# A change to a kernel

A Trainium2 kernel in Tile for eight cores. Each change is traced through the code before it is run; then its result is given, and at the end why.

## The inputs

From the reference program:

~~~python
kernel_name = 'mk_flamingo_gated_d1_seqx_r4_1cbab5'
~~~

The reference program's inputs, by name, type and shape, before any split over the cores:

~~~text
x: bfloat16 [2, 1024, 256]
ctx_1024: bfloat16 [2, 64, 256]
g_xattn: bfloat16 [1]
g_ffn: bfloat16 [1]
L0_xattn_Wq: bfloat16 [256, 1024]
L0_xattn_Wk: bfloat16 [256, 1024]
L0_xattn_Wv: bfloat16 [256, 1024]
L0_xattn_Wo: bfloat16 [1024, 256]
L0_xattn_bo: bfloat16 [256]
L0_ffn_gate_w: bfloat16 [256, 8]
L0_ffn_w1: bfloat16 [8, 256, 1024]
L0_ffn_b1: bfloat16 [8, 1024]
L0_ffn_w2: bfloat16 [8, 1024, 256]
L0_ffn_b2: bfloat16 [8, 256]
~~~

## The kernel

This version passes the check below.

~~~python
from concourse import mybir
import concourse.bass as bass
from concourse.masks import make_identity
BF = mybir.dt.bfloat16
F32 = mybir.dt.float32
U32 = mybir.dt.uint32
AF = mybir.ActivationFunctionType
ALU = mybir.AluOpType
AX = mybir.AxisListType
WF = 768
def input_shard_spec():
    return {"x": ("core_a", ("core_b", "hbm"), None), "ctx_1024": ("core_a", None, None)}
def kernel(tc, ins, outs):
    nc = tc.nc
    V, S, P, T = nc.vector, nc.scalar, nc.gpsimd, nc.tensor
    pid = V.partition_id()
    with (
        tc.sbuf_pool(name="sb", bufs=1) as sb,
        tc.psum_pool(name="ps", bufs=8) as ps,
        nc.allow_low_precision(reason="bf16 probabilities and residual"),
        tc.manual_schedule(),
    ):
        n_ps = [0]
        def bank(dt=F32):
            n_ps[0] += 1
            return ps.tile([128, 512 if dt == F32 else 1024], dt, tag="bank", name=f"bank{n_ps[0]}")
        def tile(shape, dt, name):
            return sb.tile(shape, dt, name=name)
        xt = tile([128, 2, 256], BF, "xt")
        xsrc = ins["x"].rearrange("o (t p) d -> p (o t) d", p=128)
        ctx = tile([64, 256], BF, "ctx")
        wq = tile([128, 2, 1024], BF, "wq")
        wk = tile([128, 2, 1024], BF, "wk")
        wv = tile([128, 2, 1024], BF, "wv")
        wo = tile([128, 8, 256], BF, "wo")
        qsrc = ins["L0_xattn_Wq"].rearrange("(c p) f -> p c f", p=128)
        nc.sync.dma_start(out=xt[:, 0, :], in_=xsrc[:, 0, :])
        S.dma_start(out=xt[:, 1, :], in_=xsrc[:, 1, :])
        nc.sync.dma_start(out=ctx[:], in_=ins["ctx_1024"].rearrange("o k d -> (o k) d"))
        nc.sync.dma_start(out=wk[:], in_=ins["L0_xattn_Wk"].rearrange("(c p) f -> p c f", p=128))
        S.dma_start(out=wq[:, :, 0:512], in_=qsrc[:, :, 0:512])
        nc.sync.dma_start(out=wq[:, :, 512:1024], in_=qsrc[:, :, 512:1024])
        nc.sync.dma_start(out=wv[:], in_=ins["L0_xattn_Wv"].rearrange("(c p) f -> p c f", p=128))
        nc.sync.dma_start(out=wo[:], in_=ins["L0_xattn_Wo"].rearrange("(c p) f -> p c f", p=128))
        gx = tile([128, 2], BF, "gx")
        nc.sync.dma_start(out=gx[:, 0:1], in_=ins["g_xattn"][:].unsqueeze(0).broadcast_to([128, 1]))
        nc.sync.dma_start(out=gx[:, 1:2], in_=ins["g_ffn"][:].unsqueeze(0).broadcast_to([128, 1]))
        bo = tile([1, 256], BF, "bo")
        nc.sync.dma_start(out=bo[:], in_=ins["L0_xattn_bo"][:].unsqueeze(0))
        gate = tile([128, 2, 8], BF, "gate")
        nc.sync.dma_start(out=gate[:], in_=ins["L0_ffn_gate_w"].rearrange("(c p) e -> p c e", p=128))
        b1r = tile([64, 128], BF, "b1r")
        nc.sync.dma_start(out=b1r[:], in_=ins["L0_ffn_b1"].rearrange("e (j p) -> (e j) p", p=128))
        b2 = tile([1, 8 * 256], BF, "b2")
        nc.sync.dma_start(out=b2[:], in_=ins["L0_ffn_b2"][:].flatten().unsqueeze(0))
        w1p = tile([128, 8, 2, WF], BF, "w1p")
        for e in range(8):
            nc.sync.dma_start(
                out=w1p[:, e], in_=ins["L0_ffn_w1"][e].rearrange("(c p) f -> p c f", p=128)[:, :, 0:WF]
            )
        warm = tile([128, 512], BF, "warm")
        V.memset(warm[:], 0.0)
        ones = tile([1, 128], BF, "ones")
        V.memset(ones[:], 1.0)
        onesf = tile([1, 128], F32, "onesf")
        V.memset(onesf[:], 1.0)
        eps = tile([128, 1], F32, "eps")
        V.memset(eps[:], 1e-5)
        ind2 = tile([128, 2], BF, "ind2")
        V.memset(ind2[:], 0.0)
        V.memset(ind2[0:64, 0:1], 1.0)
        V.memset(ind2[64:128, 1:2], 1.0)
        onesq = tile([128, 128], BF, "onesq")
        V.memset(onesq[:], 1.0 / 256.0)
        nmx = tile([128, 2, 128], BF, "nmx")
        V.memset(nmx[:], 0.0)
        rcx = tile([128, 2, 128], BF, "rcx")
        V.memset(rcx[:], 0.0)
        ident = tile([128, 128], BF, "ident")
        make_identity(nc, ident[:])
        ktb = tile([128, 8, 128], BF, "ktb")
        P.memset(ktb[:], 0.0)
        epad = tile([128, 16, 64], BF, "epad")
        P.tensor_copy(epad[:], ident[:, 0:16].unsqueeze(2).broadcast_to([128, 16, 64]))
        vtb = tile([128, 8, 128], BF, "vtb")
        P.memset(vtb[:], 0.0)
        epad2 = epad[:].rearrange("p (j h) k -> p j (h k)", h=2)
        S.preload_act_table_set("natural_log_exp_and_others")
        def dummies(n):
            w = bank()
            for _ in range(n):
                T.matmul(w[:], lhsT=warm[:, 0:128], rhs=warm[:], start=True, stop=True)
        dummies(6)
        st1 = tile([128, 2, 6], F32, "st1")
        mv1 = tile([128, 2, 2], F32, "mv1")
        ln1 = tile([128, 2], F32, "ln1")
        rs1 = tile([128, 2], F32, "rs1")
        xn = tile([128, 2, 256], BF, "xn")
        xnT = tile([128, 2, 256], BF, "xnT")
        for t in range(2):
            V.bn_stats(out=st1[:, t, :], in_=xt[:, t, :])
            V.bn_aggr(out=mv1[:, t, :], in_=st1[:, t, :])
            S.activation(out=ln1[:, t : t + 1], in_=mv1[:, t, 1:2], func=AF.Ln, bias=eps[:])
            S.activation(out=rs1[:, t : t + 1], in_=ln1[:, t : t + 1], func=AF.Exp, scale=-0.5)
        ctxT = tile([128, 2, 64], BF, "ctxT")
        tp = bank(BF)
        for c in range(2):
            T.transpose(tp[:, c * 64 : (c + 1) * 64], ctx[:, c * 128 : (c + 1) * 128], ident[0:64, 0:64])
        S.copy(ctxT[:].rearrange("p c k -> p (c k)"), tp[:, 0:128])
        dummies(3)
        for t in range(2):
            V.tensor_scalar(
                xn[:, t, :], xt[:, t, :], mv1[:, t, 0:1], rs1[:, t : t + 1], op0=ALU.subtract, op1=ALU.mult
            )
        for t in range(2):
            tp = bank(BF)
            for c in range(2):
                T.transpose(tp[:, c * 128 : (c + 1) * 128], xn[:, t, c * 128 : (c + 1) * 128], ident[:])
            V.tensor_copy(xnT[:, :, t * 128 : (t + 1) * 128], tp[:, 0:256].rearrange("p (c k) -> p c k", c=2))
        def ctx_proj(w):
            b = bank()
            for j in range(8):
                for c in range(2):
                    T.matmul(
                        b[:, j * 64 : (j + 1) * 64],
                        lhsT=w[:, c, j * 128 : (j + 1) * 128],
                        rhs=ctxT[:, c, :],
                        start=(c == 0),
                        stop=(c == 1),
                    )
            return b[:].rearrange("p (j k) -> p j k", j=8)
        kb = ctx_proj(wk)
        S.mul(ktb[0:64, :, 0:64], kb[0:64], 0.125)
        V.tensor_scalar(ktb[64:128, :, 64:128], kb[64:128], 0.125, None, op0=ALU.mult)
        qT = tile([128, 8, 256], BF, "qT")
        for g in range(4):
            b = bank()
            for jj in range(2):
                j = 2 * g + jj
                for c in range(2):
                    T.matmul(
                        b[:, jj * 256 : (jj + 1) * 256],
                        lhsT=wq[:, c, j * 128 : (j + 1) * 128],
                        rhs=xnT[:, c, :],
                        start=(c == 0),
                        stop=(c == 1),
                    )
            dst = qT[:, 2 * g : 2 * g + 2, :].rearrange("p j k -> p (j k)")
            if g % 2 == 1:
                V.tensor_copy(dst, b[:])
            else:
                S.copy(dst, b[:])
        def tok(t):
            return slice(t * 128, (t + 1) * 128)
        for t in range(2):
            for hf in range(2):
                b = bank()
                for jj in range(4):
                    j = hf * 4 + jj
                    T.matmul(b[:, jj * 128 : (jj + 1) * 128], lhsT=qT[:, j, tok(t)], rhs=ktb[:, j, :], start=True, stop=True)
                V.tensor_reduce(
                    out=nmx[:, t, hf * 8 : hf * 8 + 8],
                    in_=b[:].rearrange("p (h k) -> p h k", h=8),
                    axis=AX.X,
                    op=ALU.max,
                    negate=True,
                )
            if t == 0:
                vb = ctx_proj(wv)
                S.copy(vtb[0:64, :, 0:64], vb[0:64])
                S.copy(vtb[64:128, :, 64:128], vb[64:128])
        nmT = tile([128, 2, 128], BF, "nmT")
        et = tile([128, 2, 8, 128], BF, "et")
        vwo = tile([128, 8, 256], BF, "vwo")
        def vwo_group(g):
            b = bank()
            for jj in range(2):
                j = 2 * g + jj
                T.matmul(b[:, jj * 256 : (jj + 1) * 256], lhsT=vtb[:, j, :], rhs=wo[:, j, :], start=True, stop=True)
            S.copy(vwo[:, 2 * g : 2 * g + 2, :].rearrange("p j k -> p (j k)"), b[:])
        vwo_group(0)
        vwo_group(1)
        for t in range(2):
            tp = bank(BF)
            T.transpose(tp[:, 0:128], nmx[:, t, :], ident[:])
            S.copy(nmT[:, t, :], tp[:, 0:128])
            for hf in range(2):
                b = bank()
                for jj in range(4):
                    j = hf * 4 + jj
                    o = b[:, jj * 128 : (jj + 1) * 128]
                    T.matmul(o, lhsT=ktb[:, j, :], rhs=qT[:, j, tok(t)], start=True, stop=False)
                    T.matmul(o, lhsT=epad2[:, j, :], rhs=nmT[:, t, :], start=False, stop=True)
                S.activation(
                    out=et[:, t, hf * 4 : hf * 4 + 4, :].rearrange("p j k -> p (j k)"), in_=b[:], func=AF.Exp
                )
        vwo_group(2)
        vwo_group(3)
        g2 = tile([128, 2], F32, "g2")
        tg = tile([128, 2], F32, "tg")
        P.tensor_scalar(g2[:], gx[:], 2.0, 80.0, op0=ALU.mult, op1=ALU.min)
        S.activation(out=g2[:], in_=g2[:], func=AF.Exp)
        V.tensor_scalar(g2[:], g2[:], 1.0, None, op0=ALU.add)
        V.reciprocal(tg[:], g2[:])
        V.tensor_scalar(tg[:], tg[:], -2.0, 1.0, op0=ALU.mult, op1=ALU.add)
        pT = tile([128, 2, 8, 128], BF, "pT")
        rT = tile([128, 2, 128], BF, "rT")
        xb = tile([128, 2, 256], BF, "xb")
        tgbo = tile([128, 256], F32, "tgbo")
        x2 = tile([128, 2, 256], BF, "x2")
        st2 = tile([128, 2, 6], F32, "st2")
        mv2 = tile([128, 2, 2], F32, "mv2")
        ln2 = tile([128, 2], F32, "ln2")
        rs2 = tile([128, 2], F32, "rs2")
        rsb = tile([128, 2], BF, "rsb")
        obank = []
        for t in range(2):
            sm = bank()
            for j in range(8):
                T.matmul(sm[:, 2 * j : 2 * j + 2], lhsT=et[:, t, j, :], rhs=ind2[:], start=True, stop=True)
            V.reciprocal(rcx[:, t, 0:16], sm[:, 0:16])
            tp = bank(BF)
            T.transpose(tp[:, 0:128], rcx[:, t, :], ident[:])
            V.tensor_copy(rT[:, t, :], tp[:, 0:128])
            for hf in range(2):
                b = bank()
                for jj in range(4):
                    j = hf * 4 + jj
                    T.matmul(b[:, jj * 128 : (jj + 1) * 128], lhsT=epad2[:, j, :], rhs=rT[:, t, :], start=True, stop=True)
                js = slice(hf * 4, hf * 4 + 4)
                V.tensor_tensor(
                    pT[:, t, js, :].rearrange("p j k -> p (j k)"),
                    et[:, t, js, :].rearrange("p j k -> p (j k)"),
                    b[:],
                    op=ALU.mult,
                )
            if t == 0:
                bb = bank()
                T.matmul(bb[:, 0:256], lhsT=ones[:], rhs=bo[:], start=True, stop=True)
                S.mul(tgbo[:], bb[:, 0:256], tg[:, 0:1])
                P.tensor_tensor(
                    xb[:], xt[:], tgbo[:].unsqueeze(1).broadcast_to([128, 2, 256]), op=ALU.add
                )
            o = bank()
            for j in range(8):
                T.matmul(o[:, 0:256], lhsT=pT[:, t, j, :], rhs=vwo[:, j, :], start=(j == 0), stop=(j == 7))
            obank.append(o)
        for t in range(2):
            V.scalar_tensor_tensor(x2[:, t, :], obank[t][:, 0:256], tg[:, 0:1], xb[:, t, :], op0=ALU.mult, op1=ALU.add)
            V.bn_stats(out=st2[:, t, :], in_=x2[:, t, :])
            V.bn_aggr(out=mv2[:, t, :], in_=st2[:, t, :])
            S.activation(out=ln2[:, t : t + 1], in_=mv2[:, t, 1:2], func=AF.Ln, bias=eps[:])
            S.activation(out=rsb[:, t : t + 1], in_=ln2[:, t : t + 1], func=AF.Exp, scale=-0.5)
            S.activation(out=rs2[:, t : t + 1], in_=ln2[:, t : t + 1], func=AF.Exp, scale=-0.5)
        S.preload_act_table(AF.Gelu)
        gb = bank()
        for c in range(2):
            T.matmul(gb[:, 0:8], lhsT=onesq[:], rhs=gate[:, c, :], start=(c == 0), stop=(c == 1))
        gatec = tile([128, 2, 8], F32, "gatec")
        V.tensor_tensor(gatec[:], gate[:], gb[:, 0:8].unsqueeze(1).broadcast_to([128, 2, 8]), op=ALU.subtract)
        P.tensor_scalar(gatec[:], gatec[:], 1.0 / 1024.0, None, op0=ALU.mult)
        tp1 = bank(BF)
        T.transpose(tp1[:, 0:64], b1r[:], ident[0:64, 0:64])
        b1T = tile([128, 64], F32, "b1T")
        S.copy(b1T[:], tp1[:, 0:64])
        x2n = tile([128, 2, 256], BF, "x2n")
        x2nT = tile([128, 2, 256], BF, "x2nT")
        def ln2_apply(t):
            V.tensor_scalar(
                x2n[:, t, :], x2[:, t, :], mv2[:, t, 0:1], rs2[:, t : t + 1], op0=ALU.subtract, op1=ALU.mult
            )
        def x2n_transpose(t):
            tp = bank(BF)
            for c in range(2):
                T.transpose(tp[:, c * 128 : (c + 1) * 128], x2n[:, t, c * 128 : (c + 1) * 128], ident[:])
            V.tensor_copy(x2nT[:, :, tok(t)], tp[:, 0:256].rearrange("p (c k) -> p c k", c=2))
        ln2_apply(0)
        cs = bank()
        for c in range(2):
            for t in range(2):
                T.matmul(
                    cs[:, c : c + 1], lhsT=x2[:, t, c * 128 : (c + 1) * 128], rhs=rsb[:, t : t + 1], start=(t == 0), stop=(t == 1)
                )
        cssb = tile([128, 2], F32, "cssb")
        V.tensor_copy(cssb[:], cs[:, 0:2])
        lg = bank()
        for c in range(2):
            T.matmul(lg[0:1, 0:8], lhsT=cssb[:, c : c + 1], rhs=gatec[:, c, :], start=(c == 0), stop=(c == 1))
        lgsb = tile([1, 8], F32, "lgsb")
        V.tensor_copy(lgsb[:], lg[0:1, 0:8])
        lallx = tile([1, 12, 8], F32, "lall")
        lall = lallx[:, 0:8, :]
        b2b = tile([128, 8, 256], BF, "b2b")
        with tc.collective(replica_groups=[list(range(8))], shared_outs=[lall], sems=1) as cc:
            (recv,) = cc.sems
            inc = cc.remote_dma_broadcast_einops(lall, lgsb[:], remote_sem=recv, repeat="R p f -> S p R f")
            ln2_apply(1)
            x2n_transpose(0)
            x2n_transpose(1)
            for q in range(4):
                b = bank()
                T.matmul(b[:], lhsT=ones[:], rhs=b2[:, q * 512 : (q + 1) * 512], start=True, stop=True)
                S.copy(b2b[:, 2 * q : 2 * q + 2, :].rearrange("p e f -> p (e f)"), b[:])
            dummies(4)
            cc.wait_inc(recv, inc, acquire=[lall])
        logit = tile([1, 8], F32, "logit")
        boff = (pid >> 2) * 32
        V.tensor_reduce(
            out=logit[:],
            in_=lallx[:].rearrange("p r e -> p (r e)")[:, bass.ds(boff, 32)].rearrange("p (r e) -> p e r", r=4),
            axis=AX.X,
            op=ALU.add,
        )
        top = tile([1, 8], F32, "top")
        V.max(top[:], logit[:])
        idx = tile([1, 8], U32, "idx")
        V.max_index(idx[:], top[:], logit[:])
        def load_idx(eng, k):
            return eng.value_load(idx[0:1, k : k + 1], min_val=0, max_val=7)
        w1r = tile([128, 2, 2, 1024 - WF], BF, "w1r")
        w2s = tile([128, 2, 8, 256], BF, "w2s")
        es = [load_idx(nc.sync, k) for k in range(2)]
        for k in range(2):
            nc.sync.dma_start(
                out=w1r[:, k],
                in_=ins["L0_ffn_w1"][bass.ds(es[k], 1)].rearrange("o (c p) f -> p (o c) f", p=128)[:, :, WF:1024],
            )
        for k in range(2):
            nc.sync.dma_start(
                out=w2s[:, k], in_=ins["L0_ffn_w2"][bass.ds(es[k], 1)].rearrange("o (c p) f -> p (o c) f", p=128)
            )
        b1s = tile([128, 2, 8], F32, "b1s")
        ev = []
        for k in range(2):
            ev.append(load_idx(V, k))
            V.tensor_copy(b1s[:, k, :], b1T[:, bass.ds(ev[k] * 8, 8)])
        d = tile([1, 1], F32, "d")
        V.tensor_sub(d[:], top[:, 0:1], top[:, 1:2])
        th = tile([1, 1], F32, "th")
        S.activation(out=th[:], in_=d[:], func=AF.Tanh, scale=0.5)
        cw1 = tile([1, 2], F32, "cw1")
        V.tensor_scalar(cw1[:, 0:1], th[:], 0.5, 0.5, op0=ALU.mult, op1=ALU.add)
        V.tensor_scalar(cw1[:, 1:2], th[:], -0.5, 0.5, op0=ALU.mult, op1=ALU.add)
        hT = tile([128, 2, 8, 256], BF, "hT")
        ep = []
        cw = tile([128, 2], F32, "cw")
        x2b = tile([128, 2, 256], F32, "x2b")
        def ffn1(k, g):
            b = bank()
            for jj in range(2):
                j = 2 * g + jj
                for c in range(2):
                    if j * 128 < WF:
                        w = w1p[:, bass.ds(ep[k], 1), c, j * 128 : (j + 1) * 128].rearrange("p o f -> p (o f)")
                    else:
                        w = w1r[:, k, c, j * 128 - WF : (j + 1) * 128 - WF]
                    T.matmul(b[:, jj * 256 : (jj + 1) * 256], lhsT=w, rhs=x2nT[:, c, :], start=(c == 0), stop=(c == 1))
            for jj in range(2):
                j = 2 * g + jj
                S.activation(
                    out=hT[:, k, j, :], in_=b[:, jj * 256 : (jj + 1) * 256], func=AF.Gelu, bias=b1s[:, k, j : j + 1]
                )
        for k in range(2):
            ep.append(load_idx(T, k))
            for g in range(3):
                ffn1(k, g)
            if k == 0:
                cb = bank()
                T.matmul(cb[:, 0:2], lhsT=onesf[:], rhs=cw1[:], start=True, stop=True)
                V.tensor_scalar(cw[:], cb[:, 0:2], tg[:, 1:2], None, op0=ALU.mult)
                for t in range(2):
                    for kk in range(2):
                        V.scalar_tensor_tensor(
                            x2b[:, t, :],
                            b2b[:, bass.ds(ev[kk], 1), :].rearrange("p o f -> p (o f)"),
                            cw[:, kk : kk + 1],
                            x2[:, t, :] if kk == 0 else x2b[:, t, :],
                            op0=ALU.mult,
                            op1=ALU.add,
                        )
        for k in range(2):
            ffn1(k, 3)
        acc = tile([128, 2, 256], F32, "acc")
        y = tile([128, 2, 256], BF, "y")
        for k in range(2):
            for t in range(2):
                b = bank()
                for j in range(8):
                    T.matmul(b[:, 0:256], lhsT=hT[:, k, j, tok(t)], rhs=w2s[:, k, j, :], start=(j == 0), stop=(j == 7))
                src = x2b if k == 0 else acc
                dst = acc if k == 0 else y
                V.scalar_tensor_tensor(
                    dst[:, t, :], b[:, 0:256], cw[:, k : k + 1], src[:, t, :], op0=ALU.mult, op1=ALU.add
                )
        osrc = outs[0].rearrange("b (r t p) d -> p (b r) t d", p=128, t=2)
        for t in range(2):
            yall = tile([128, 8, 256], BF, f"yall{t}")
            with tc.collective(replica_groups=[list(range(8))], shared_outs=[yall[:]], sems=1) as cc:
                (recv,) = cc.sems
                inc = cc.remote_dma_broadcast_einops(yall[:], y[:, t, :], remote_sem=recv, repeat="R p f -> S p R f")
                cc.wait_inc(recv, inc, acquire=[yall[:]])
            nc.sync.dma_start(out=osrc[:, :, t, :], in_=yall[:])
~~~

## The check

Each version is built for the chip and then run in the instruction-level simulator with its race detector on. The run must end, and the outputs must be finite and agree with the reference within bounds. A version can fail by a data race, a semaphore race, a deadlock, NaN or inf, wrong values, a read of memory that it has not written, or a refusal by the build. The simulator fills memory that was never written with NaN and refuses most reads of bytes that still belong to an earlier tile. Tile gives a tile its slot at its first write; tiles of one tag take their slots in the order in which the code first writes them, while other ready work may be reordered; a deadlock over slots is found when the kernel is built.

## Change 1, to the kernel above

~~~diff
--- before.py
+++ after.py
@@ -1,5 +1,7 @@
+from contextlib import ExitStack
 from concourse import mybir
 import concourse.bass as bass
+from concourse.libnrt import CoreAddress, get_dma_mask_from_physical, logical_to_physical_core_id
 from concourse.masks import make_identity
 BF = mybir.dt.bfloat16
 F32 = mybir.dt.float32
@@ -19,6 +21,7 @@
         tc.psum_pool(name="ps", bufs=8) as ps,
         nc.allow_low_precision(reason="bf16 probabilities and residual"),
         tc.manual_schedule(),
+        ExitStack() as stack,
     ):
         n_ps = [0]
         def bank(dt=F32):
@@ -27,26 +30,24 @@
         def tile(shape, dt, name):
             return sb.tile(shape, dt, name=name)
         xt = tile([128, 2, 256], BF, "xt")
-        xsrc = ins["x"].rearrange("o (t p) d -> p (o t) d", p=128)
         ctx = tile([64, 256], BF, "ctx")
         wq = tile([128, 2, 1024], BF, "wq")
         wk = tile([128, 2, 1024], BF, "wk")
         wv = tile([128, 2, 1024], BF, "wv")
         wo = tile([128, 8, 256], BF, "wo")
         qsrc = ins["L0_xattn_Wq"].rearrange("(c p) f -> p c f", p=128)
-        nc.sync.dma_start(out=xt[:, 0, :], in_=xsrc[:, 0, :])
-        S.dma_start(out=xt[:, 1, :], in_=xsrc[:, 1, :])
-        nc.sync.dma_start(out=ctx[:], in_=ins["ctx_1024"].rearrange("o k d -> (o k) d"))
+        nc.sync.dma_start(out=xt[:], in_=ins["x"].rearrange("o (t p) d -> p (o t) d", p=128))
+        S.dma_start(out=ctx[:], in_=ins["ctx_1024"].rearrange("o k d -> (o k) d"))
         nc.sync.dma_start(out=wk[:], in_=ins["L0_xattn_Wk"].rearrange("(c p) f -> p c f", p=128))
-        S.dma_start(out=wq[:, :, 0:512], in_=qsrc[:, :, 0:512])
+        nc.sync.dma_start(out=wq[:, :, 0:512], in_=qsrc[:, :, 0:512])
         nc.sync.dma_start(out=wq[:, :, 512:1024], in_=qsrc[:, :, 512:1024])
         nc.sync.dma_start(out=wv[:], in_=ins["L0_xattn_Wv"].rearrange("(c p) f -> p c f", p=128))
         nc.sync.dma_start(out=wo[:], in_=ins["L0_xattn_Wo"].rearrange("(c p) f -> p c f", p=128))
         gx = tile([128, 2], BF, "gx")
         nc.sync.dma_start(out=gx[:, 0:1], in_=ins["g_xattn"][:].unsqueeze(0).broadcast_to([128, 1]))
         nc.sync.dma_start(out=gx[:, 1:2], in_=ins["g_ffn"][:].unsqueeze(0).broadcast_to([128, 1]))
-        bo = tile([1, 256], BF, "bo")
-        nc.sync.dma_start(out=bo[:], in_=ins["L0_xattn_bo"][:].unsqueeze(0))
+        bo = tile([128, 256], BF, "bo")
+        nc.sync.dma_start(out=bo[:], in_=ins["L0_xattn_bo"][:].unsqueeze(0).broadcast_to([128, 256]))
         gate = tile([128, 2, 8], BF, "gate")
         nc.sync.dma_start(out=gate[:], in_=ins["L0_ffn_gate_w"].rearrange("(c p) e -> p c e", p=128))
         b1r = tile([64, 128], BF, "b1r")
@@ -72,25 +73,33 @@
         V.memset(ind2[64:128, 1:2], 1.0)
         onesq = tile([128, 128], BF, "onesq")
         V.memset(onesq[:], 1.0 / 256.0)
-        nmx = tile([128, 2, 128], BF, "nmx")
-        V.memset(nmx[:], 0.0)
-        rcx = tile([128, 2, 128], BF, "rcx")
-        V.memset(rcx[:], 0.0)
+        nmx = tile([128, 2, 16], BF, "nmx")
+        rcx = tile([128, 2, 16], BF, "rcx")
+        mone = tile([128, 2], F32, "mone")
+        V.memset(mone[:], -1.0)
         ident = tile([128, 128], BF, "ident")
         make_identity(nc, ident[:])
         ktb = tile([128, 8, 128], BF, "ktb")
         P.memset(ktb[:], 0.0)
-        epad = tile([128, 16, 64], BF, "epad")
-        P.tensor_copy(epad[:], ident[:, 0:16].unsqueeze(2).broadcast_to([128, 16, 64]))
         vtb = tile([128, 8, 128], BF, "vtb")
         P.memset(vtb[:], 0.0)
-        epad2 = epad[:].rearrange("p (j h) k -> p j (h k)", h=2)
+        yall = [tile([128, 7, 256], BF, f"yall{t}") for t in range(2)]
+        for t in range(2):
+            P.memset(yall[t][:], 0.0)
+        lallx = tile([1, 12, 8], F32, "lall")
+        lall = lallx[:, 0:8, :]
+        cc = stack.enter_context(
+            tc.collective(
+                replica_groups=[list(range(8))], shared_outs=[lall, yall[0][:], yall[1][:]], sems=3
+            )
+        )
+        recv = cc.sems
         S.preload_act_table_set("natural_log_exp_and_others")
         def dummies(n):
             w = bank()
             for _ in range(n):
                 T.matmul(w[:], lhsT=warm[:, 0:128], rhs=warm[:], start=True, stop=True)
-        dummies(6)
+        dummies(5)
         st1 = tile([128, 2, 6], F32, "st1")
         mv1 = tile([128, 2, 2], F32, "mv1")
         ln1 = tile([128, 2], F32, "ln1")
@@ -107,7 +116,7 @@
         for c in range(2):
             T.transpose(tp[:, c * 64 : (c + 1) * 64], ctx[:, c * 128 : (c + 1) * 128], ident[0:64, 0:64])
         S.copy(ctxT[:].rearrange("p c k -> p (c k)"), tp[:, 0:128])
-        dummies(3)
+        dummies(2)
         for t in range(2):
             V.tensor_scalar(
                 xn[:, t, :], xt[:, t, :], mv1[:, t, 0:1], rs1[:, t : t + 1], op0=ALU.subtract, op1=ALU.mult
@@ -146,105 +155,115 @@
                         stop=(c == 1),
                     )
             dst = qT[:, 2 * g : 2 * g + 2, :].rearrange("p j k -> p (j k)")
-            if g % 2 == 1:
+            if g == 1:
                 V.tensor_copy(dst, b[:])
             else:
                 S.copy(dst, b[:])
         def tok(t):
             return slice(t * 128, (t + 1) * 128)
-        for t in range(2):
-            for hf in range(2):
-                b = bank()
-                for jj in range(4):
-                    j = hf * 4 + jj
-                    T.matmul(b[:, jj * 128 : (jj + 1) * 128], lhsT=qT[:, j, tok(t)], rhs=ktb[:, j, :], start=True, stop=True)
-                V.tensor_reduce(
-                    out=nmx[:, t, hf * 8 : hf * 8 + 8],
-                    in_=b[:].rearrange("p (h k) -> p h k", h=8),
-                    axis=AX.X,
-                    op=ALU.max,
-                    negate=True,
-                )
-            if t == 0:
-                vb = ctx_proj(wv)
-                S.copy(vtb[0:64, :, 0:64], vb[0:64])
-                S.copy(vtb[64:128, :, 64:128], vb[64:128])
-        nmT = tile([128, 2, 128], BF, "nmT")
+        def row_max(t, hf):
+            b = bank()
+            for jj in range(4):
+                j = hf * 4 + jj
+                T.matmul(b[:, jj * 128 : (jj + 1) * 128], lhsT=qT[:, j, tok(t)], rhs=ktb[:, j, :], start=True, stop=True)
+            V.tensor_reduce(
+                out=nmx[:, t, hf * 8 : hf * 8 + 8],
+                in_=b[:].rearrange("p (h k) -> p h k", h=8),
+                axis=AX.X,
+                op=ALU.max,
+                negate=True,
+            )
         et = tile([128, 2, 8, 128], BF, "et")
         vwo = tile([128, 8, 256], BF, "vwo")
-        def vwo_group(g):
+        def scores_T(t):
+            banks = [bank(), bank()]
+            for j in range(8):
+                o = banks[j // 4][:, (j % 4) * 128 : (j % 4 + 1) * 128]
+                T.matmul(o, lhsT=ktb[:, j, :], rhs=qT[:, j, tok(t)], start=(j % 4 == 0), stop=False, skip_group_check=True)
+            return banks
+        def per_key(src, t, h):
+            return src[:, t, h : h + 1].broadcast_to([128, 64])
+        def minus_max(t, banks, hf):
+            for j in range(hf * 4, hf * 4 + 4):
+                for hh in range(2):
+                    o = banks[hf][hh * 64 : hh * 64 + 64, (j % 4) * 128 : (j % 4 + 1) * 128]
+                    T.matmul(o, lhsT=per_key(nmx, t, 2 * j + hh), rhs=ident[:], start=False, stop=True, skip_group_check=True)
+        def exps(t, banks, hf):
+            S.activation(
+                out=et[:, t, hf * 4 : hf * 4 + 4, :].rearrange("p j k -> p (j k)"), in_=banks[hf][:], func=AF.Exp
+            )
+        pT = tile([128, 2, 8, 128], BF, "pT")
+        def sums(t):
+            sm = bank()
+            for j in range(8):
+                T.matmul(sm[:, 2 * j : 2 * j + 2], lhsT=et[:, t, j, :], rhs=ind2[:], start=True, stop=True)
+            V.reciprocal(rcx[:, t, 0:16], sm[:, 0:16])
+        row_max(0, 0)
+        row_max(0, 1)
+        vb = ctx_proj(wv)
+        S.copy(vtb[0:64, :, 0:64], vb[0:64])
+        V.tensor_copy(vtb[64:128, :, 64:128], vb[64:128])
+        row_max(1, 0)
+        row_max(1, 1)
+        sb0 = scores_T(0)
+        for hf in range(2):
+            minus_max(0, sb0, hf)
+            exps(0, sb0, hf)
+        def vwo_group(q, copy):
             b = bank()
             for jj in range(2):
-                j = 2 * g + jj
+                j = 2 * q + jj
                 T.matmul(b[:, jj * 256 : (jj + 1) * 256], lhsT=vtb[:, j, :], rhs=wo[:, j, :], start=True, stop=True)
-            S.copy(vwo[:, 2 * g : 2 * g + 2, :].rearrange("p j k -> p (j k)"), b[:])
-        vwo_group(0)
-        vwo_group(1)
-        for t in range(2):
-            tp = bank(BF)
-            T.transpose(tp[:, 0:128], nmx[:, t, :], ident[:])
-            S.copy(nmT[:, t, :], tp[:, 0:128])
-            for hf in range(2):
-                b = bank()
-                for jj in range(4):
-                    j = hf * 4 + jj
-                    o = b[:, jj * 128 : (jj + 1) * 128]
-                    T.matmul(o, lhsT=ktb[:, j, :], rhs=qT[:, j, tok(t)], start=True, stop=False)
-                    T.matmul(o, lhsT=epad2[:, j, :], rhs=nmT[:, t, :], start=False, stop=True)
-                S.activation(
-                    out=et[:, t, hf * 4 : hf * 4 + 4, :].rearrange("p j k -> p (j k)"), in_=b[:], func=AF.Exp
-                )
-        vwo_group(2)
-        vwo_group(3)
+            copy(vwo[:, 2 * q : 2 * q + 2, :].rearrange("p j k -> p (j k)"), b[:])
         g2 = tile([128, 2], F32, "g2")
         tg = tile([128, 2], F32, "tg")
+        xb = tile([128, 2, 256], BF, "xb")
         P.tensor_scalar(g2[:], gx[:], 2.0, 80.0, op0=ALU.mult, op1=ALU.min)
+        vwo_group(0, V.tensor_copy)
+        sb1 = scores_T(1)
+        minus_max(1, sb1, 0)
+        exps(1, sb1, 0)
+        sums(0)
+        minus_max(1, sb1, 1)
+        exps(1, sb1, 1)
         S.activation(out=g2[:], in_=g2[:], func=AF.Exp)
-        V.tensor_scalar(g2[:], g2[:], 1.0, None, op0=ALU.add)
-        V.reciprocal(tg[:], g2[:])
-        V.tensor_scalar(tg[:], tg[:], -2.0, 1.0, op0=ALU.mult, op1=ALU.add)
-        pT = tile([128, 2, 8, 128], BF, "pT")
-        rT = tile([128, 2, 128], BF, "rT")
-        xb = tile([128, 2, 256], BF, "xb")
-        tgbo = tile([128, 256], F32, "tgbo")
+        P.tensor_scalar(g2[:], g2[:], 1.0, None, op0=ALU.add)
+        P.tensor_tensor(tg[:], g2[:], mone[:], op=ALU.pow)
+        P.tensor_scalar(tg[:], tg[:], -2.0, 1.0, op0=ALU.mult, op1=ALU.add)
+        for t in range(2):
+            P.scalar_tensor_tensor(xb[:, t, :], bo[:], tg[:, 0:1], xt[:, t, :], op0=ALU.mult, op1=ALU.add)
+        def probs(t):
+            b = bank(BF)
+            for j in range(8):
+                for hh in range(2):
+                    o = b[hh * 64 : hh * 64 + 64, j * 128 : (j + 1) * 128]
+                    T.transpose(o, per_key(rcx, t, 2 * j + hh), ident[:])
+                if j % 4 == 3:
+                    js = slice(j - 3, j + 1)
+                    V.tensor_tensor(
+                        pT[:, t, js].rearrange("p j k -> p (j k)"),
+                        et[:, t, js].rearrange("p j k -> p (j k)"),
+                        b[:, (j - 3) * 128 : (j + 1) * 128],
+                        op=ALU.mult,
+                    )
+        obank = [bank(), bank()]
+        def attn_out(t):
+            for j in range(8):
+                T.matmul(obank[t][:, 0:256], lhsT=pT[:, t, j, :], rhs=vwo[:, j, :], start=(j == 0), stop=(j == 7))
+        probs(0)
+        vwo_group(1, S.copy)
+        vwo_group(2, V.tensor_copy)
+        sums(1)
+        vwo_group(3, S.copy)
+        attn_out(0)
+        probs(1)
+        attn_out(1)
         x2 = tile([128, 2, 256], BF, "x2")
         st2 = tile([128, 2, 6], F32, "st2")
         mv2 = tile([128, 2, 2], F32, "mv2")
         ln2 = tile([128, 2], F32, "ln2")
         rs2 = tile([128, 2], F32, "rs2")
         rsb = tile([128, 2], BF, "rsb")
-        obank = []
-        for t in range(2):
-            sm = bank()
-            for j in range(8):
-                T.matmul(sm[:, 2 * j : 2 * j + 2], lhsT=et[:, t, j, :], rhs=ind2[:], start=True, stop=True)
-            V.reciprocal(rcx[:, t, 0:16], sm[:, 0:16])
-            tp = bank(BF)
-            T.transpose(tp[:, 0:128], rcx[:, t, :], ident[:])
-            V.tensor_copy(rT[:, t, :], tp[:, 0:128])
-            for hf in range(2):
-                b = bank()
-                for jj in range(4):
-                    j = hf * 4 + jj
-                    T.matmul(b[:, jj * 128 : (jj + 1) * 128], lhsT=epad2[:, j, :], rhs=rT[:, t, :], start=True, stop=True)
-                js = slice(hf * 4, hf * 4 + 4)
-                V.tensor_tensor(
-                    pT[:, t, js, :].rearrange("p j k -> p (j k)"),
-                    et[:, t, js, :].rearrange("p j k -> p (j k)"),
-                    b[:],
-                    op=ALU.mult,
-                )
-            if t == 0:
-                bb = bank()
-                T.matmul(bb[:, 0:256], lhsT=ones[:], rhs=bo[:], start=True, stop=True)
-                S.mul(tgbo[:], bb[:, 0:256], tg[:, 0:1])
-                P.tensor_tensor(
-                    xb[:], xt[:], tgbo[:].unsqueeze(1).broadcast_to([128, 2, 256]), op=ALU.add
-                )
-            o = bank()
-            for j in range(8):
-                T.matmul(o[:, 0:256], lhsT=pT[:, t, j, :], rhs=vwo[:, j, :], start=(j == 0), stop=(j == 7))
-            obank.append(o)
         for t in range(2):
             V.scalar_tensor_tensor(x2[:, t, :], obank[t][:, 0:256], tg[:, 0:1], xb[:, t, :], op0=ALU.mult, op1=ALU.add)
             V.bn_stats(out=st2[:, t, :], in_=x2[:, t, :])
@@ -263,6 +282,7 @@
         T.transpose(tp1[:, 0:64], b1r[:], ident[0:64, 0:64])
         b1T = tile([128, 64], F32, "b1T")
         S.copy(b1T[:], tp1[:, 0:64])
+        dummies(3)
         x2n = tile([128, 2, 256], BF, "x2n")
         x2nT = tile([128, 2, 256], BF, "x2nT")
         def ln2_apply(t):
@@ -288,21 +308,17 @@
             T.matmul(lg[0:1, 0:8], lhsT=cssb[:, c : c + 1], rhs=gatec[:, c, :], start=(c == 0), stop=(c == 1))
         lgsb = tile([1, 8], F32, "lgsb")
         V.tensor_copy(lgsb[:], lg[0:1, 0:8])
-        lallx = tile([1, 12, 8], F32, "lall")
-        lall = lallx[:, 0:8, :]
         b2b = tile([128, 8, 256], BF, "b2b")
-        with tc.collective(replica_groups=[list(range(8))], shared_outs=[lall], sems=1) as cc:
-            (recv,) = cc.sems
-            inc = cc.remote_dma_broadcast_einops(lall, lgsb[:], remote_sem=recv, repeat="R p f -> S p R f")
-            ln2_apply(1)
-            x2n_transpose(0)
-            x2n_transpose(1)
-            for q in range(4):
-                b = bank()
-                T.matmul(b[:], lhsT=ones[:], rhs=b2[:, q * 512 : (q + 1) * 512], start=True, stop=True)
-                S.copy(b2b[:, 2 * q : 2 * q + 2, :].rearrange("p e f -> p (e f)"), b[:])
-            dummies(4)
-            cc.wait_inc(recv, inc, acquire=[lall])
+        inc = cc.remote_dma_broadcast_einops(lall, lgsb[:], remote_sem=recv[0], repeat="R p f -> S p R f")
+        ln2_apply(1)
+        x2n_transpose(0)
+        x2n_transpose(1)
+        for q in range(4):
+            b = bank()
+            T.matmul(b[:], lhsT=ones[:], rhs=b2[:, q * 512 : (q + 1) * 512], start=True, stop=True)
+            S.copy(b2b[:, 2 * q : 2 * q + 2, :].rearrange("p e f -> p (e f)"), b[:])
+        dummies(4)
+        cc.wait_inc(recv[0], inc, acquire=[lall])
         logit = tile([1, 8], F32, "logit")
         boff = (pid >> 2) * 32
         V.tensor_reduce(
@@ -316,18 +332,22 @@
         idx = tile([1, 8], U32, "idx")
         V.max_index(idx[:], top[:], logit[:])
         def load_idx(eng, k):
-            return eng.value_load(idx[0:1, k : k + 1], min_val=0, max_val=7)
+            return eng.value_load(
+                idx[0:1, k : k + 1],
+                min_val=0,
+                max_val=7,
+                skip_runtime_bounds_check_because="max_index over 8 values returns 0..7",
+            )
         w1r = tile([128, 2, 2, 1024 - WF], BF, "w1r")
         w2s = tile([128, 2, 8, 256], BF, "w2s")
-        es = [load_idx(nc.sync, k) for k in range(2)]
-        for k in range(2):
-            nc.sync.dma_start(
+        for k, eng in ((0, nc.sync), (1, S)):
+            e = load_idx(eng, k)
+            eng.dma_start(
                 out=w1r[:, k],
-                in_=ins["L0_ffn_w1"][bass.ds(es[k], 1)].rearrange("o (c p) f -> p (o c) f", p=128)[:, :, WF:1024],
-            )
-        for k in range(2):
-            nc.sync.dma_start(
-                out=w2s[:, k], in_=ins["L0_ffn_w2"][bass.ds(es[k], 1)].rearrange("o (c p) f -> p (o c) f", p=128)
+                in_=ins["L0_ffn_w1"][bass.ds(e, 1)].rearrange("o (c p) f -> p (o c) f", p=128)[:, :, WF:1024],
+            )
+            eng.dma_start(
+                out=w2s[:, k], in_=ins["L0_ffn_w2"][bass.ds(e, 1)].rearrange("o (c p) f -> p (o c) f", p=128)
             )
         b1s = tile([128, 2, 8], F32, "b1s")
         ev = []
@@ -382,21 +402,48 @@
             ffn1(k, 3)
         acc = tile([128, 2, 256], F32, "acc")
         y = tile([128, 2, 256], BF, "y")
-        for k in range(2):
-            for t in range(2):
-                b = bank()
-                for j in range(8):
-                    T.matmul(b[:, 0:256], lhsT=hT[:, k, j, tok(t)], rhs=w2s[:, k, j, :], start=(j == 0), stop=(j == 7))
+        fb = {(k, t): bank() for t in range(2) for k in range(2)}
+        done = {(k, t): 0 for t in range(2) for k in range(2)}
+        def ffn2(t, k, js):
+            b = fb[k, t]
+            for j in js:
+                n = done[k, t]
+                T.matmul(b[:, 0:256], lhsT=hT[:, k, j, tok(t)], rhs=w2s[:, k, j, :], start=(n == 0), stop=(n == 7))
+                done[k, t] = n + 1
+            if done[k, t] == 8:
                 src = x2b if k == 0 else acc
                 dst = acc if k == 0 else y
                 V.scalar_tensor_tensor(
                     dst[:, t, :], b[:, 0:256], cw[:, k : k + 1], src[:, t, :], op0=ALU.mult, op1=ALU.add
                 )
-        osrc = outs[0].rearrange("b (r t p) d -> p (b r) t d", p=128, t=2)
-        for t in range(2):
-            yall = tile([128, 8, 256], BF, f"yall{t}")
-            with tc.collective(replica_groups=[list(range(8))], shared_outs=[yall[:]], sems=1) as cc:
-                (recv,) = cc.sems
-                inc = cc.remote_dma_broadcast_einops(yall[:], y[:, t, :], remote_sem=recv, repeat="R p f -> S p R f")
-                cc.wait_inc(recv, inc, acquire=[yall[:]])
-            nc.sync.dma_start(out=osrc[:, :, t, :], in_=yall[:])
+        ffn2(0, 0, range(6))
+        ffn2(1, 0, range(6))
+        ffn2(0, 1, range(6))
+        ffn2(0, 0, (6, 7))
+        ffn2(0, 1, (6, 7))
+        ffn2(1, 0, (6, 7))
+        ffn2(1, 1, range(8))
+        total = {}
+        for arm in tc.SwitchCoreId([mybir.EngineType.Pool], n=128):
+            rank = arm.logical % 8
+            root = logical_to_physical_core_id(arm.logical - rank, arm.node_id_4)
+            if rank:
+                to = CoreAddress.from_physical(root)
+                for t in range(2):
+                    cc.remote_dma(
+                        yall[t][:, rank - 1, :],
+                        y[:, t, :],
+                        remote_sem=recv[1 + t],
+                        pid=to.pnc,
+                        routing_id=arm.pa.rid,
+                        dma_engine_mask=get_dma_mask_from_physical(arm.pa.phys, root),
+                    )
+            else:
+                peers = [logical_to_physical_core_id(arm.logical + r, arm.node_id_4) for r in range(1, 8)]
+                n_inc = sum(get_dma_mask_from_physical(p, arm.pa.phys).bit_count() for p in peers)
+                for t in range(2):
+                    cc.wait_inc(recv[1 + t], n_inc, acquire=[yall[t][:]])
+        odst = outs[0].rearrange("b (r t p) d -> p (b r) t d", p=128, t=2)
+        for t in range(2):
+            nc.sync.dma_start(out=odst[:, 0, t, :], in_=y[:, t, :])
+            nc.sync.dma_start(out=odst[:, 1:8, t, :], in_=yall[t][:])
~~~

### Trace

1. Hunks in order.
 - Imports; an `ExitStack` is entered last in the `with`.
 - `xt` becomes one DMA; `ctx` moves to the Activation queue; `wq[:, :, 0:512]` moves to sync; `bo` becomes [128,256] by a broadcast load.
 - `nmx` and `rcx` shrink to [128,2,16] without memset; `mone` is added; `epad` goes.
 - `yall[0..1]` [128,7,256] are zeroed on Pool; one collective opens with three semaphores.
 - Attention becomes `row_max`, `scores_T`, `minus_max`, `exps`, `sums`, `probs`, `attn_out`; the gate arithmetic moves to Pool.
 - Dummy counts change; the `lall` exchange uses `recv[0]`.
 - The k=1 index load, with its weight DMAs, moves to Activation.
 - Second FFN matmuls are interleaved over four banks; the final broadcast becomes a gather to rank 0 through `SwitchCoreId`.

2. Is every byte of the shrunken `nmx` and `rcx` written before its read? `row_max(t, hf)` writes columns hf*8 to hf*8+7; all four calls precede `scores_T(1)`, and the two for t=0 precede `minus_max(0, ...)`. `sums(t)` writes `rcx[:, t, 0:16]`; `sums(0)` precedes `probs(0)` and `sums(1)` precedes `probs(1)`. The 128-wide transposes that needed the padding zeros are gone. Closed.

3. Written-bits in `scores_T(0)`. Bank 0: j=0 has `start=True`, M=128, so the bits of the whole 2 KiB bank are cleared in four quadrants, then columns 0..127 are written and set. j=1 has start False on columns 128..255: bits clear, so it overwrites. j=3 does the same on 384..511. j=4 restarts in the second bank. The Trainium skill's PSUM page names this as a workable idiom: `first_mm` only on the first matmul in the bank, disjoint columns after it.

4. `minus_max(0, sb0, 0)`: j=0, hh=0 writes partitions 0..63, columns 0..127, start False; the bits there are set, so it adds. The stationary operand is `nmx[:, 0, 0:1]` broadcast to 64 columns (bf16, step 0 along the free dim), the moving operand is `ident`. Result [m, n] = sum over p of nmx[p, h] * ident[p, n] = nmx[n, h], for all 64 keys m. hh=1 gives head 2j+1 on partitions 64..127, a legal column tile start, and `ktb` places the odd head's keys there. Last: j=7, head 15, columns 384..511 of `banks[1]`. The value matches the removed `epad2` and `nmT` product. `bank` is fp32, so 512 columns fit.

5. `probs(0)`: `bank(BF)` is 1024 bf16, 2 KiB. j=0 transposes a [128,64] broadcast of `rcx` into [64,128] at partitions 0..63 and 64..127. Dtypes agree, runs are 128 long and start at even offsets, so the paired 2-byte writes land properly. j=7 ends at column 1023. At j=3 Vector reads columns 0..511 of a bank whose columns 512..1023 the PE writes next. Can that collide? Tile serialises same-bank accesses of two engines within a tensor, so j=4 follows the read. The multiply has one PSUM input (`b`) and one from SBUF (`et`).

6. PSUM slots. `obank` is created before `probs(0)` but first written in `attn_out`. In code order the attention part holds `sb0` (two), then `sb1` (two) with a `vwo` or `sums` bank, then `obank` with `probs`, `vwo` and `sums` banks. Every one except `obank` has its last reader just after it. In the tail, `fb` first writes are (0,0), (0,1), (1,0), (1,1) by (k, t): four banks beside `ffn1` banks whose Gelu readers do not depend on `fb`. No cycle appears.

7. `ffn2` counts. (t0,k0) runs 0..5, then 6,7 and reaches 8, giving `acc[0]`. (t0,k1) runs 0..5, then 6,7, giving `y[0]` from `acc[0]`, already written in code order. (t1,k0) finishes and gives `acc[1]`; (t1,k1) runs 0..7 and gives `y[1]`. Start fires at n=0 and stop at n=7 once each; each group has its own bank, so no start clears another group.

8. Gate on Pool: `g2` = min(2g, 80), exp on Activation, +1, then `pow` with `mone` = -1 gives 1/g2, then -2/g2 + 1, which is tanh(g). All operands are SBUF. `mone` is [128,2] fp32, filled by Vector. `xb[:, t, :]` = bo*tg + xt, equal to the removed pair. Does Pool accept `pow` and `scalar_tensor_tensor`? The Trainium skill does not say; no printed line refutes it. `tg[:, 1:2]` is also computed.

9. Index loads: sync takes k=0, Activation k=1. Both depend on `idx` from `max_index`; DMAs issued by Activation are HWDGE, no casts. `w1r[:, k]` and `w2s[:, k]` are both filled for k=0,1.

10. Gather. Is the zeroing of `yall` ordered before peers' writes? The memsets precede the collective that lists both in `shared_outs`, the mechanism by which readiness is published; moreover each core's send follows its wait for all eight `lall` contributions. Whether the root's own contribution trails its memset rests on collective code not printed.

11. Semaphore numbers. Rank r sends `y[:, t, :]` into `yall[t][:, r - 1, :]` (r=1 slot 0, r=7 slot 6) and increments `recv[1 + t]`. The root sums `bit_count()` of `get_dma_mask_from_physical(p, arm.pa.phys)` over seven peers, the same function and pair the sender uses. Three semaphores separate the three exchanges, so no wait can be met by another exchange's counts. How `remote_dma` counts and takes `routing_id` is not printed.

12. Output. On the root, row 0 comes from `y` and rows 1..7 from `yall` after `wait_inc(..., acquire=[yall[t][:]])`. The two destinations are disjoint slices. On other ranks rows 1..7 are the zeros and row 0 is that rank's `y`: finite, but incomplete. Formerly every core held the full result. Which core's output is compared is not printed; if every core's is, this is wrong values.

13. Leftovers: `ones` is still used for `b2`; `total` is unused; SBUF shrinks through `epad`, `tgbo`, `nmT`, `rT` and the shorter `yall`.

14. Weighing: attention arithmetic, written-bits, slots and counts hold. The riskiest new access is the peers' write into the root's `yall`, closed by `cc.wait_inc(recv[1 + t], n_inc, acquire=[yall[t][:]])` and the early memsets. The residual doubt is the non-root outputs, then Pool's `pow`. The forecast is a pass.

Verdict before the run: it passes the check (chance of passing: 73 in 100).

### Result

The version was refused by the build.

~~~text
ValueError: I-379: Engine Pool is invalid for TensorScalarPtr instruction. Must be DVE. A scalar_tensor_tensor runs only on the Vector engine (DVE), and the compiler refuses the program. Use nc.vector.scalar_tensor_tensor
~~~

## Trying a fix

The message names engine Pool, TensorScalarPtr and `scalar_tensor_tensor`, which the build accepts on Vector alone. The change added the one such call on Pool, `P.scalar_tensor_tensor(xb[:, t, :], bo[:], tg[:, 0:1], xt[:, t, :], ...)`, where `P` is `nc.gpsimd`. Step 8 left open whether Pool accepts it. The other such calls already use `V`, so this one has to move there; a split on Pool would round `bo*tg` to bf16. A second refusal lies behind it: the change also gave `value_load` the keyword `skip_runtime_bounds_check_because`, which the build answers with a TypeError as unexpected. The call passed before with `min_val=0, max_val=7` alone, so only that keyword goes; `load_idx` is the one place that holds it.

~~~diff
--- before.py
+++ after.py
@@ -232,5 +232,5 @@
         P.tensor_scalar(tg[:], tg[:], -2.0, 1.0, op0=ALU.mult, op1=ALU.add)
         for t in range(2):
-            P.scalar_tensor_tensor(xb[:, t, :], bo[:], tg[:, 0:1], xt[:, t, :], op0=ALU.mult, op1=ALU.add)
+            V.scalar_tensor_tensor(xb[:, t, :], bo[:], tg[:, 0:1], xt[:, t, :], op0=ALU.mult, op1=ALU.add)
         def probs(t):
             b = bank(BF)
@@ -337,5 +337,4 @@
                 min_val=0,
                 max_val=7,
-                skip_runtime_bounds_check_because="max_index over 8 values returns 0..7",
             )
         w1r = tile([128, 2, 2, 1024 - WF], BF, "w1r")
~~~

Vector takes the fused form, all inputs being in SBUF from partition 0. Its wait for `tg` rests on Pool and on the exponential of `g2`, none of which needs `probs(0)`, so no cycle arises. `value_load` returns to the arguments that passed before. Still in doubt are Pool's `pow`, the `SwitchCoreId` arms and the gather's count, and the outputs of other cores are incomplete. A pass is somewhat likelier than a failure. Chance of passing: 62 in 100.

The patched version passed the check.

The patched version builds and passes the check, so Vector accepts the call; it was not run on a chip. The patch cures the refusal and gives up Pool for this one sum. "a split on Pool would round `bo*tg` to bf16" is too strong: an F32 `tgbo`, as before the change, would not. No printed result shows the TypeError, and no printed run tested the keyword's removal alone, so that hunk is not proven.

## Why change 1 failed

The deciding rule is about the engine, and it comes from the message: this fused form belongs to Vector. The message names neither a shape nor a memory, and `bo`, `tg`, `xt` and `xb` are all in SBUF, so Pool's lack of access to PSUM is not the cause. Before the change the same value was made by `S.mul` from a PSUM bank and a Pool `tensor_tensor` add, so Pool never received the fused form.

On a chip. The build refuses this version, so no program exists and nothing reaches a chip.

The trace in hindsight. Step 8 is where the trace went wrong. It reached the exact instruction, asked "Does Pool accept `pow` and `scalar_tensor_tensor`?", and went on with "no printed line refutes it", which treated a missing rule as permission. The printed code gave a hint: before the change every `scalar_tensor_tensor` was on `V`, while `P` issued `tensor_scalar`, `tensor_tensor`, `tensor_copy` and `memset`. The form was new on Pool. Step 14 then named only "Pool's `pow`" as residual doubt on Pool and dropped the fused form, so its forecast of a pass was wrong; the patched version keeps the `pow` line and passes.

The doubt in step 12 about the outputs of the other cores was no fault for this check: the patched version leaves the gather as it was and passes. Step 9 did not ask whether `eng.value_load` takes the new keyword, although a new argument to a builder is as open a question as a new engine.

To carry over. When a change moves arithmetic to Pool, check each instruction form against the engine: by the message here, `scalar_tensor_tensor` is accepted on Vector only, whereas `tensor_scalar` with immediates and `tensor_tensor` passed on Pool. A form that the earlier code issues only on Vector is an open question, not a closed one.
